# A change to a kernel

A Trainium2 kernel in raw Bass. Each change is traced through the code before it is run; then its result is given, and at the end why.

## The inputs

From the reference program:

~~~python
kernel_name = 'mk_gnn_ffn_d1_gnn_r8_0d09bc'
_drawn_inputs = setup_inputs
def setup_inputs(seed: int=0):
    np.random.seed(seed)
    _w = jnp.asarray
    def _rec_inputs():
        import jax
        import jax.numpy as jnp
        _gk = jax.random.key(seed)
        x = -0.000125 + 0.9999 * jax.random.normal(jax.random.fold_in(_gk, 1), (8192, 512), jnp.float32)
        src = jax.random.randint(jax.random.fold_in(_gk, 2), (131072,), 0, 8192, jnp.int32)
        dst = jax.random.randint(jax.random.fold_in(_gk, 3), (131072,), 0, 8192, jnp.int32)
        _o = jnp.argsort(dst, stable=True)
        src = src[_o]
        dst = dst[_o]
        edge_weight = jax.random.uniform(jax.random.fold_in(_gk, 12), (131072,), jnp.float32, 0.0, 0.999998)
        return (x, src, dst, edge_weight)
    x, src, dst, edge_weight = _rec_inputs()
    def _L0_gnn_setup():
        import jax, jax.numpy as jnp
        import numpy as np
        N_NODES = 8192
        N_EDGES = 65536
        FEAT_DIM = 512
        EMBED_DIM = 512
        key = jax.random.key(seed)
        k1, k2, k3, k4, k5 = jax.random.split(key, 5)
        x = jax.random.normal(k1, (N_NODES, FEAT_DIM), dtype=jnp.float32)
        limit = float(np.sqrt(6.0 / (EMBED_DIM + FEAT_DIM)))
        weight = jax.random.uniform(k2, (EMBED_DIM, FEAT_DIM), dtype=jnp.float32, minval=-limit, maxval=limit)
        row = jax.random.randint(k3, (N_EDGES,), 0, N_NODES, dtype=jnp.int64)
        col = jax.random.randint(k4, (N_EDGES,), 0, N_NODES, dtype=jnp.int64)
        vals = jax.random.uniform(k5, (N_EDGES,), dtype=jnp.float32)
        return {'x': x, 'weight': weight, 'row': row, 'col': col, 'vals': vals}
    _L0_gnn_all = _L0_gnn_setup()
    _L0_gnn_in = {k: v for k, v in _L0_gnn_all.items() if k in ('weight',)}
    del _L0_gnn_all
    def _L0_ffn_setup():
        import jax, jax.numpy as jnp
        import numpy as np
        MARK_AX = 0
        OP_MUL = 1
        OPCODE_BASE = 2
        ALU_LO, ALU_HI = (64, 80)
        AX_CARRY_LO, AX_CARRY_HI = (96, 112)
        OUTPUT_LO, OUTPUT_HI = (128, 144)
        NIB_A, NIB_B, RESULT, OP_START = (0, 1, 2, 3)
        GE_DIM = 160
        N_POS = 8
        N_LAYERS = 7
        OPCODE = 27
        def _decode_nibble(x16):
            return jnp.argmax(x16 > 0.5, axis=-1).astype(x16.dtype)
        key = jax.random.key(seed)
        k1, k2, k3 = jax.random.split(key, 3)
        x_bd = jax.random.uniform(k1, (4, 1024, 512), dtype=jnp.float32)
        W = jax.random.normal(k2, (N_LAYERS, GE_DIM, GE_DIM), dtype=jnp.float32) * 0.05
        b = jax.random.normal(k3, (N_LAYERS, GE_DIM), dtype=jnp.float32) * 0.01
        return {'x_bd': x_bd, 'W': W, 'b': b}
    _L0_ffn_all = _L0_ffn_setup()
    _L0_ffn_in = {k: v for k, v in _L0_ffn_all.items() if k in ('W', 'b')}
    del _L0_ffn_all
    return {'x': x, 'src': src, 'dst': dst, 'edge_weight': edge_weight, 'L0_gnn_weight': _L0_gnn_in['weight'], 'L0_ffn_W': _L0_ffn_in['W'], 'L0_ffn_b': _L0_ffn_in['b']}
def setup_inputs(seed=0):
    import zlib
    import numpy as np
    out = dict(_drawn_inputs(seed))
    spreads = {}
    factors = {}
    for name, (base, spread) in spreads.items():
        noise = np.random.default_rng([zlib.crc32(name.encode()), seed]).standard_normal(out[name].shape)
        drawn = base * np.exp(spread * noise) if base else spread * noise
        out[name] = jnp.asarray(drawn.astype(out[name].dtype))
    for name, factor in factors.items():
        out[name] = (out[name] * factor).astype(out[name].dtype)
    return out
~~~

## The kernel

This version passes the check below. Parts that the changes do not touch are left out, as marked.

~~~python
from contextlib import ExitStack
from itertools import chain, islice
import concourse.bass as bass
from concourse import mybir
F32 = mybir.dt.float32
I32 = mybir.dt.int32
I16 = mybir.dt.int16
BF16 = mybir.dt.bfloat16
ALU = mybir.AluOpType
ACT = mybir.ActivationFunctionType
AX_X = mybir.AxisListType.X
def gnn_ffn(nc, x, src, dst, edge_weight, gnn_w, ffn_w, ffn_b, out):
    P = 128
    N, D = x.shape
    E = src.shape[0]
    T = N // P
    KD = D // P
    PARTS = 4
    NC = E // (P * PARTS)
    NS = NC + T - 1
    NSP = NC + T
    AHEAD = 8
    MORE = 2 * AHEAD
# ... lines 24 to 36 left out
    L, G = ffn_w.shape[0], ffn_w.shape[1]
    GH = G // 2
    GP = 96
    LH = L - 2
    NT = 4
    QUARTERS = 4
    QT = T // QUARTERS
# ... lines 44 to 50 stand in the diff
    IN_A, IN_B, IN_OP, RESULT = 0, 1, 3 + 27, 2
    NIB0, OUT0 = 64, 128
    EPS = 1e-5
    MAGIC = float(3 << 22)
    assert N == 1 << KEY and 1 << QB == NC * P and NC + T < D and T == 64 and 32 * PARTS <= P
    def sort_slots():
# ... lines 57 to 86 left out
    def plan():
# ... lines 88 to 93 left out
        for g in range(2):
            for at, (what, _, _) in enumerate(SORT_SLOTS):
# ... lines 96 to 104 left out
                    is_open = True
                elif what != "rest":
                    is_open = False
                vector += vector_times.get(what, 0.0)
                inverts.append(0)
                while b < LOADS and (vector > start + (b * LT + 1) * tile or what in ON_TENSOR and b <= n // LT):
# ... lines 111 to 116 stand in the diff
        left = [(g, slot) for g in range(1, PARTS) for slot in SORT_SLOTS[HEAD if g == 1 else 0:]]
        def share(what):
            return {"keys": 1.0, "weights": 1.0, "turned": 1.2, "flip": 0.4, "rest": 0.5}.get(what, 0.7)
        shares = [share(what) for _, (what, _, _) in left]
        room = ((PARTS - 1) * NS - LAST_STEPS) / sum(shares)
        found, at = [0] * (PARTS * NS), 0.0
        for (g, _), of_one in zip(left, shares):
# ... lines 124 to 128 left out
    ctx = ExitStack()
    with ctx:
        def sb(name, shape, dt=F32):
            return ctx.enter_context(nc.sbuf_tensor(name, shape, dt))
        def sem(name):
            return ctx.enter_context(nc.semaphore(name))
        h_dram = nc.dram_tensor("h_rows", [N, D], F32, kind="Internal").ap()
        x1 = sb("x1", [P, T, D])
        EARLY = 2 * LH * 2 * GP + 4 * GP + 4 * 2 * GS
        AT_S = RING * D
        AT_EARLY = AT_S + SR * P
        AT_IOTA = AT_EARLY + EARLY
        AT_DATA = AT_IOTA + N // 2
# ... lines 142 to 145 left out
        def carver(start, end):
            at = [start]
            def carve(n, dt=F32):
                at[0] += n
                assert at[0] <= end, (at[0], end)
                v = region[:, at[0] - n:at[0]]
                return v if dt == F32 else v.bitcast(dt)
            return carve
        carve = carver(0, AT_IOTA)
# ... lines 155 to 161 left out
        carve = carver(AT_EARLY, AT_IOTA)
        all_fwT = carve(2 * LH * 2 * GP)[0:GP, :]
        fwT = all_fwT.rearrange("p (h l e) -> p h l e", h=2, l=LH)
        all_fw_in = carve(4 * GP)[0:GP, :]
        fw_in = all_fw_in.rearrange("p (s e) -> p s e", s=2)
        act_f = carve(4 * 2 * GS)[0:GP, :].rearrange("p (b h n) -> p b h n", b=2, h=2)
# ... lines 168 to 176 stand in the diff
        swaps = [rest[:, i * NC // 2:(i + 1) * NC // 2].bitcast(I32) for i in range(2)]
        low_kept = rest[:, NC:NC + NC // 2]
        below = low_kept
        over = rest[0:T, 0:NSP]
        carve = carver(AT_TAB, REGION)
        tile_of = carve(NSP).bitcast(I32)
        chunk_end = carve(NC).bitcast(I32)
# ... lines 184 to 195 stand in the diff
        f_val = carve(QT * 4).rearrange("p (t g) -> p t g", t=QT)
        marked = carve(T)
        place = carve(T)
        all_sd = carve(T)
        all_rstd = carve(T)
        all_mean = carve(T)
# ... lines 202 to 214 stand in the diff
        filled = carve(1)[0:1, :]
# ... lines 216 to 221 stand in the diff
        ones = sb("ones", [P, P])
        part_i = sb("part_i", [P, 1], I32)
        part_f = sb("part_f", [P, 1])
        odd_i = sb("odd_i", [P, 1], I32)
        odd_sign = sb("odd_sign", [P, 2])
        top_f = sb("top_f", [P, NC // P])
# ... lines 228 to 231 left out
        eps = sb("eps", [P, 1])
# ... lines 233 to 237 left out
        all_sum, all_sq = x_sum, x_sq
        neg_mean = sb("neg_mean", [P, 1])
        rev = sb("rev", [P, 64])
        bias = sb("bias", [GP, 2, L - 1])
        fw_out = sb("fw_out", [GP, 2])
        b_out = sb("b_out", [1, 1])
        psum = ctx.enter_context(nc.psum_tensor("psum", [P, 8 * D], F32))
        banks = psum[:, 0:AGG * D].rearrange("p (t f) -> p t f", t=AGG)
# ... lines 246 to 251 stand in the diff
        s_w = sem("w_loaded")
        s_edge = [[sem(f"{what}_loaded{g}") for what in ("src", "dst", "weight")] for g in range(PARTS)]
        s_x = [sem(f"x_loaded{i}") for i in range(LOADS)]
        s_const = sem("constants")
        s_v = sem("vector_steps")
        s_sort = [sem(f"sort_steps{g}") for g in range(PARTS)]
        s_turn_k = [sem(f"keys_turned_psum{g}") for g in range(PARTS)]
        s_turn_w = [sem(f"weights_turned_psum{g}") for g in range(PARTS)]
        s_key_in = [sem(f"keys_turned{g}") for g in range(PARTS)]
        s_wgt_in = [sem(f"weights_turned{g}") for g in range(PARTS)]
        s_index = sem("parts_indexed")
        s_fin = [sem(f"staircase_steps{g}") for g in range(PARTS)]
        s_stair = [sem(f"staircase_sums{g}") for g in range(PARTS)]
# ... lines 265 to 274 left out
        s_op = sem("spreads_ready")
        s_done = sem("steps_summed")
        s_seed = sem("banks_seeded")
        s_agg = sem("tiles_added")
        s_x1 = sem("x1_ready")
        s_fw, s_win, s_fb = sem("ffn_w_loaded"), sem("ffn_in_loaded"), sem("ffn_b_loaded")
        s_fz = sem("ffn_in_cleared")
        s_fwt, s_fwe = sem("ffn_w_transposed"), sem("ffn_w_evacuated")
        s_ev = sem("tile_steps")
        s_norm = sem("normalise_steps")
        s_gain = sem("gain_and_shift_ready")
        s_alldev = sem("all_deviations")
        s_seq = sem("place_steps")
        s_y = sem("outputs_but_one_hots")
        s_ln = sem("feature_steps")
        s_mark = sem("marks_ready")
        s_rank2 = sem("quarter_ranked")
        s_place = sem("quarter_placed")
# ... lines 293 to 295 left out
        s_fs = [sem(f"layer_half{h}_summed") for h in range(2)]
        s_fa = [sem(f"layer_half{h}_ready") for h in range(2)]
        s_res = sem("results_summed")
        s_rese = sem("results_read")
        s_quarter = sem("quarter_answered")
        s_sp = sem("answers_spread")
        s_spe = sem("answers_picked")
# ... lines 303 to 310 left out
        def at_least(eng, semaphore, value):
            if not (isinstance(value, int) and value == 0):
                eng.wait_ge(semaphore, value)
        def ranges(g, i):
            first, last = max(0, i - NC + 1), min(T - 1, i)
# ... lines 316 to 323 left out
        def progress(turn):
            steps = turns = buffer = 0
            for what, _, _ in SORT_SLOTS:
                if what == "turn":
                    if turns == turn:
                        break
                    turns += 1
# ... lines 331 to 347 stand in the diff
                for to, given, done_by in zip((src_f[g].bitcast(I32), dst_i[g], weight[g]), (src, dst, edge_weight), s_edge[g]):
                    sp.dma_start(to, given.rearrange("(g p t) -> g p t", g=PARTS, p=P)[g]).then_inc(done_by, 16)
            def load_x(i):
                n = T // LOADS
                sp.dma_start(x1[:, i * n:(i + 1) * n, :],
                             x[i * n * P:(i + 1) * n * P, :].rearrange("(t p) f -> p t f", p=P)).then_inc(s_x[i], 16)
# ... lines 354 to 365 left out
            def load_ffn():
                sp.wait_ge(s_fz, 4)
                for h in range(2):
                    sp.dma_start(fw_load[:, h, :, :], ffn_w[1:L - 1, h * GH:(h + 1) * GH, :].rearrange("l e d -> e l d")
                                 ).then_inc(s_fw, 16)
                    yield
                with nc.allow_non_contiguous_dma(reason="columns of the first layer, and the biases: a few hundred words"):
# ... lines 373 to 377 left out
                    for h in range(2):
                        e = slice(h * GH, (h + 1) * GH)
                        sp.dma_start(bias[0:GH, h, :], ffn_b[0:L - 1, e].rearrange("l e -> e l")).then_inc(s_fb, 16)
# ... lines 381 to 384 left out
                    sp.dma_start(b_out[:, :], ffn_b[L - 1:L, RESULT:RESULT + 1]).then_inc(s_fb, 16)
# ... lines 386 to 390 left out
            def free(c):
# ... lines 392 to 397 left out
                sp.wait_ge(s_done, ended[0])
# ... lines 399 to 408 left out
            def store_hots(h):
                for k in range(h * (QT // NH), (h + 1) * (QT // NH)):
                    t = slice(k * NH, (k + 1) * NH)
                    sp.wait_ge(s_hot, k + 1)
                    sp.dma_start(out_v[:, t, 0:late], x1[:, t, 0:late]).then_inc(s_out, 16)
            for h in range(QUARTERS):
                t = slice(h * QT, (h + 1) * QT)
                sp.wait_ge(s_y, (h + 1) * QT)
                sp.dma_start(out_v[:, t, late:D], x1[:, t, late:D]).then_inc(s_out, 16)
# ... lines 418 to 420 left out
            sp.wait_ge(s_out, 16 * (QUARTERS + T // NH))
        @block.gpsimd
        def _(pool):
            pool.iota(iota_p[:, :], [[1, P]], base=0, channel_multiplier=0,
                      allow_small_or_imprecise_dtypes=True).then_inc(s_const, 1)
            pool.iota(part_i[:, :], [[0, 1]], base=0, channel_multiplier=1).then_inc(s_const, 1)
            pool.iota(iota_n, [[1, N]], base=0, channel_multiplier=0,
                      allow_small_or_imprecise_dtypes=True).then_inc(s_const, 1)
            pool.memset(ones[:, :], 1.0).then_inc(s_const, 1)
# ... lines 430 to 438 left out
            for c in range(CH):
                g, i = divmod(c, NC)
                if c >= RING:
                    pool.wait_ge(s_free, c - RING + 1)
                if i == 0:
                    pool.wait_ge(s_index, g + 1)
                pool.indirect_dma_start(
                    gathered[:, (c + 1) % RING, :], None, h_dram,
                    bass.IndirectOffsetOnAxis(ap=dst_i[g][:, i:i + 1], axis=0),
# ... lines 448 to 455 stand in the diff
        @block.scalar
        def _(act):
            act.preload_act_table(ACT.Sqrt)
            act.wait_ge(s_w, 16)
            sums = [0]
            def row_sum(a, func, bias, into):
                if sums[0] > 1:
                    act.wait_ge(s_sum, sums[0] - 1)
                act.activation(junk[:, sums[0] % 2, :], a, func, bias=bias, accum_out=into).then_inc(s_sum, 1)
# ... lines 465 to 468 left out
            act.activation(w_sum[:, KD:2 * KD], w_sum[:, 0:KD], ACT.Copy, scale=-1.0 / D).then_inc(s_wmean, 1)
# ... lines 470 to 483 left out
            def x_deviations(b):
                act.wait_ge(s_sum, sums[0])
                act.activation(x_sd[:, b * LT:(b + 1) * LT], x_sq[:, b * LT:(b + 1) * LT], ACT.Sqrt, bias=eps[:, 0:1],
                               scale=1.0 / D).then_inc(s_sd, 1)
            def w_out(k):
                act.wait_ge(s_wtr, k + 1)
                act.activation(wT[:, k, :], bank(k), ACT.Copy).then_inc(s_wev, 1)
# ... lines 491 to 496 left out
            def h_rows_out(n):
# ... lines 498 to 502 left out
                act.activation(h_out[:, n % 4, :], bank(n % 4), ACT.Copy, scale=x_rstd[:, n:n + 1]).then_inc(s_hev, 1)
            turned_out = [0, 0]
            def turn_out(g):
# ... lines 506 to 509 left out
                act.activation(keys[buffer], turned_keys, ACT.Copy).then_inc(s_key_in[g], 1)
                act.wait_ge(s_turn_w[g], turn + 1)
                act.activation(weight[g], turned_weights, ACT.Copy).then_inc(s_wgt_in[g], 1)
# ... lines 513 to 552 left out
            def seed(u):
                if u >= AGG:
                    act.wait_ge(s_agg, u - AGG + 1)
                act.activation(bank((u + 1) % AGG), x1[:, u % T, :], ACT.Copy).then_inc(s_seed, 1)
# ... lines 557 to 561 left out
            for u in range(PARTS * T):
# ... lines 563 to 569 left out
                act.wait_ge(s_done, ended[0])
                if g < PARTS - 1:
                    act.activation(x1[:, n, :], bank((u + 1) % AGG), ACT.Copy).then_inc(s_agg, 1)
                else:
                    act.activation(x1[:, n, :], bank((u + 1) % AGG), ACT.Copy, accum_out=all_sum[:, n:n + 1]).then_inc(s_agg, 1)
                if u + AGG < PARTS * T:
                    seed(u + AGG)
                if g == PARTS - 1:
                    act.wait_ge(s_agg, u + 1)
                    if n:
                        act.wait_ge(s_ev, 2 * n)
                    act.activation(neg_mean[:, :], all_sum[:, n:n + 1], ACT.Copy, scale=-1.0 / D).then_inc(s_ev, 1)
# ... lines 582 to 597 stand in the diff
            def pack_tiles(h, g):
                act.wait_ge(s_place, h + 1)
                act.reg_load(base, starts[0:1, h, g * NT:(g + 1) * NT])
                act.wait_ge(s_pk, h * GROUPS + g + 1)
                for i in range(NT):
                    b = act.snap(base[i], min_val=0, max_val=SLOTS)
# ... lines 604 to 606 left out
            def layers_of_pass(between):
                for l in range(L - 1):
                    act.reg_add(layers, layers, 1)
                    for e in range(2):
                        act.wait_ge(s_fs[e], layers)
                        act.activation(act_f[:, l % 2, e, :], bank(2 * (l % 2) + e)[0:GP, 0:2 * GS], ACT.Relu,
                                       bias=bias[:, e, l:l + 1]).then_inc(s_fa[e], 1)
# ... lines 614 to 618 left out
            for h in range(QUARTERS):
                act.wait_ge(s_place, h + 1)
# ... lines 621 to 632 left out
        def _(dve):
            steps = [0]
            def step(ins):
                steps[0] += 1
                ins.then_inc(s_v, 1)
# ... lines 638 to 644 left out
            def sort_edges(g):
                done = turns = now = half = 0
# ... lines 647 to 651 left out
                for what, k, j in SORT_SLOTS:
# ... lines 653 to 662 left out
                    elif what == "flip":
                        a = keys[now]
                        dve.wait_ge(s_sort[g], done)
                        if k == 1:
                            v = a.rearrange("p (b q) -> p b q", q=4)[:, :, 2:4]
                            dve.tensor_scalar(v, v, -1.0, None, ALU.mult).then_inc(s_sort[g], 1)
# ... lines 669 to 708 left out
                    elif what == "turned":
                        turns += 1
                        if turns > (TURNS, HEAD_TURNS, 0, 0)[g]:
# ... lines 712 to 714 left out
                            dve.tensor_copy(weight[g], turned_weights).then_inc(s_wgt_in[g], 1)
                        dve.wait_ge(s_key_in[g], turns)
                    elif what == "index":
                        dve.wait_ge(s_sort[g], done)
                        dve.tensor_scalar(dst_i[g], keys[now].bitcast(I32), N - 1, None, ALU.bitwise_and
                                          ).then_inc(s_index, 1)
                    elif what == "source":
# ... lines 722 to 724 left out
                        dve.tensor_copy(src_f[g], src_i).then_inc(s_fin[g], 1)
# ... lines 726 to 746 left out
                    elif what == "rows":
# ... lines 748 to 751 left out
                        dve.scalar_tensor_tensor(chunk_end[r, :], turned_weights[r, :], float(g * NS + 1),
                                                 iota_n[r, 0:NC], ALU.add, ALU.add).then_inc(s_tab, 1)
# ... lines 754 to 757 left out
            def invert(b):
                dve.wait_ge(s_sd, b + 1)
                dve.reciprocal(x_rstd[:, b * LT:(b + 1) * LT], x_sd[:, b * LT:(b + 1) * LT]).then_inc(s_rstd, 1)
# ... lines 761 to 771 left out
            walk = counters(dve, *[f"dve_tile{k}" for k in range(MORE)])
            minus_tile, of_step = counters(dve, "dve_minus_tile", "dve_chunk")
            def build(g, i):
# ... lines 775 to 779 left out
                tile = dve.snap(walk[i % MORE], **of_tile)
                chunk = dve.snap(of_step, **of_chunk)
                slot = g * NS + i
                if slot >= SR:
                    dve.wait_ge(s_done, slot + 1 - SR)
                dve.scalar_tensor_tensor(spread[:, slot % SR, :], iota_n[:, bass.ds((tile - (g * T + 1)) * P, P)],
# ... lines 786 to 791 stand in the diff
            following = chain(second, *[sort_edges(g) for g in range(2, PARTS)])
            for at, slots in enumerate(slots_with_steps()):
# ... lines 794 to 852 stand in the diff
                    t = slice(h * QT + g * NT, h * QT + (g + 1) * NT)
                    dve.tensor_tensor(slot_hot[:, g * NT:(g + 1) * NT, :],
                                      iota_p[:, :].unsqueeze(1).to_broadcast([P, NT, P]),
                                      place[:, t].unsqueeze(2).to_broadcast([P, NT, P]), ALU.is_equal
                                      ).then_inc(s_hotf, 1)
            pass_no, = counters(dve, "results_wanted")
            def answers(h):
                def one_pass(slots):
# ... lines 861 to 867 left out
                    dve.memset(f_res[:, 1, 0:1], 0.0).then_inc(s_rese, 1)
# ... lines 869 to 875 left out
                dve.memset(f_res[:, 1, 1:2], 0.0).then_inc(s_quarter, 1)
            def add_hots(h):
                for half in range(QT // NH):
                    k = h * (QT // NH) + half
                    t = slice(k * NH, (k + 1) * NH)
                    for g in range(NH // NT):
                        dve.wait_ge(s_sp, k * (NH // NT) + g + 1)
                        for i in range(NT):
                            n = k * NH + g * NT + i
                            last = dve.scalar_tensor_tensor(junk_b[:, i * P:(i + 1) * P], iota_p[:, :], place[:, n:n + 1],
                                                            bank(6)[:, i * P:(i + 1) * P], ALU.is_equal, ALU.mult,
                                                            accum_out=f_both[:, g * NT + i:g * NT + i + 1])
                        last.then_inc(s_spe, 1)
                    dve.wait_ge(s_spe, (k + 1) * (NH // NT))
# ... lines 890 to 894 left out
                    done(dve.tensor_tensor(hot.rearrange("p t s j -> p (t s) j"),
                                           iota_p[:, 0:16].unsqueeze(1).to_broadcast([P, 2 * NH, 16]),
                                           f_pair.rearrange("p t s -> p (t s)").unsqueeze(2).to_broadcast([P, 2 * NH, 16]),
                                           ALU.is_equal))
                    done(dve.tensor_tensor(hot.rearrange("p t s j -> p t (s j)"), hot.rearrange("p t s j -> p t (s j)"),
                                           f_twice[:, :].unsqueeze(2).to_broadcast([P, NH, 32]), ALU.mult))
                    dve.wait_ge(s_y, (k + 1) * NH)
# ... lines 902 to 920 stand in the diff
        def _(pe):
            pe.wait_ge(s_const, 5)
            def turn_w():
                pe.wait_ge(s_wc, KD)
                for k in range(KD):
                    for j in range(KD):
                        last = pe.transpose(bank(k)[:, j * P:(j + 1) * P], w_load[:, j, k * P:(k + 1) * P], ident[:, :])
                    last.then_inc(s_wtr, 1)
            def turn_x(n):
# ... lines 930 to 933 left out
                for k in range(KD):
                    last = pe.transpose(bank(XT_BANK + n % 2)[:, k * P:(k + 1) * P], x1[:, n, k * P:(k + 1) * P], ident[:, :])
                last.then_inc(s_tr, 1)
            def multiply(n):
# ... lines 938 to 942 left out
                for k in range(KD):
                    last = pe.matmul(bank(n % 4), xT[:, n % 2, k, :], wT[:, k, :], start=(k == 0), stop=(k == KD - 1))
                last.then_inc(s_mm, 1)
            def turn_edges(g, turn):
# ... lines 947 to 950 left out
                for b in range(NC // P):
                    last = pe.transpose(bank(KEY_BANK)[:, b * P:(b + 1) * P], keys[buffer][:, b * P:(b + 1) * P], ident[:, :])
                last.then_inc(s_turn_k[g], 1)
# ... lines 954 to 956 left out
                for b in range(NC // P):
                    last = pe.transpose(bank(WEIGHT_BANK)[:, b * P:(b + 1) * P], weight[g][:, b * P:(b + 1) * P], ident[:, :])
                last.then_inc(s_turn_w[g], 1)
            def turn_maxima(g):
                steps, buffer = progress(TURNS)
                pe.wait_ge(s_sort[g], steps)
                for b in range(NC // P):
                    last = pe.transpose(bank(KEY_BANK)[:, b * P:(b + 1) * P], keys[buffer][:, b * P:(b + 1) * P], ident[:, :])
                last.then_inc(s_stair[g], 1)
            def sum_counts(g):
# ... lines 967 to 971 left out
                for b in range(blocks):
                    last = pe.matmul(counted[0:T, T:T + 1], below[:, b * T:(b + 1) * T], ones[:, 0:1],
                                     start=(b == 0), stop=(b == blocks - 1))
                last.then_inc(s_stair[g], 1)
# ... lines 976 to 995 left out
            turn_w()
            for n in range(T):
                if 0 < n < T - 1:
                    turn_x(n + 1)
                multiply(n)
# ... lines 1001 to 1006 stand in the diff
            def add_step(g, i):
                if i == 0:
                    pe.wait_ge(s_tab, g + 1)
                if i % MORE == 0:
                    pe.reg_load(walk, tile_of[row_of(g), i:i + MORE])
                tile = walk[i % MORE]
# ... lines 1013 to 1017 left out
                pe.wait_ge(s_op, slot + 1)
                pe.wait_ge(s_landed, chunk_wanted)
                pe.wait_ge(s_seed, tile_wanted)
                pe.matmul(banks[:, bass.ds(pe.snap(tile_wanted) % AGG, 1), :].rearrange("p t f -> p (t f)"),
                          spread[:, slot % SR, :],
                          gathered[:, bass.ds(pe.snap(chunk_wanted) % RING, 1), :].rearrange("p s f -> p (s f)"),
                          start=False, stop=True, skip_group_check=True).then_inc(s_done, 1)
            following = chain.from_iterable(((g, what) for what, _, _ in SORT_SLOTS[HEAD if g == 1 else 0:])
                                            for g in range(1, PARTS))
            for at, slots in enumerate(slots_with_steps()):
# ... lines 1028 to 1055 stand in the diff
                if k >= 2:
                    pe.wait_ge(s_pke, (k - 1) * NT)
                for i in range(NT):
                    last = pe.matmul(bank(5 + 2 * (g % 2))[0:5, i * P:(i + 1) * P], f_in[:, k * NT + i, :],
# ... lines 1060 to 1070 stand in the diff
            def one_pass(slots, between):
# ... lines 1072 to 1091 stand in the diff
                for d in range(2):
                    pe.wait_ge(s_fa[d], layers)
                pe.wait_ge(s_rese, pass_no)
                for d in range(2):
# ... lines 1096 to 1113 stand in the diff
                one_pass(slice(0, GS), between)
                pe.reg_load(go, active[0:1, h, 1:2])
                with pe.If_ne(go, 0):
                    with pe.Fori(1, PASSES) as g:
                        pe.reg_load(go, active[0:1, h, bass.ds(g, 1)])
                        with pe.If_ne(go, 0):
# ... lines 1120 to 1141 left out
~~~

## The check

Each version is built for the chip and then run in the instruction-level simulator with its race detector on. The run must end, and the outputs must be finite and agree with the reference within bounds. A version can fail by a data race, a semaphore race, a deadlock, NaN or inf, wrong values, a read of memory that it has not written, or a refusal by the build. The simulator fills memory that was never written with NaN and refuses most reads of bytes that still belong to an earlier tile. The race detector takes semaphore waits and drains, with what follows from them, as order. Queue order serves between TensorE's matmuls and transposes, except in the row-tile case below; on another engine it does not order a compute instruction's write after an earlier compute instruction's read, whatever the distance. It also counts as data races, when nothing orders them, two engines on one PSUM bank and 32-partition quadrant, reads included; two matmuls from different row tiles of one tiling mode into one bank and quadrant; and two Pool instructions in which different Q7 cores both read or both write the same 16 partitions, the cores being counted from each operand's start partition. A wait on an engine's compute instruction covers its earlier compute instructions. Most reads of SBUF or PSUM bytes last written under another tensor's name are refused, padding included.

## Change 1, to the kernel above

~~~diff
--- before.py
+++ after.py
@@ -44,7 +44,8 @@
     SLOTS = QT * P
     GROUPS = QT // NT
     NH = 8
-    FIRST_PACK = 2
+    FIRST_PACK = 1
+    FIRST_SPREAD = 2
     GS = 216
     PASSES = -(-SLOTS // GS)
     MARK_AX, OP_MUL, OPVAL = 0, 1, 2 + 27
@@ -111,6 +112,13 @@
                     inverts[-1], b = inverts[-1] + 1, b + 1
         inverts[-1] += LOADS - b
         return behind, inverts, head
+    LAST = (PARTS - 1) * NS
+    TURN_LAYER = [LAST + 20 + 20 * l for l in range(L - 2)]
+    READ_LAYER = [at + 10 for at in TURN_LAYER]
+    PREPARE = [LAST + NC + (h + 1) * QT for h in range(QUARTERS - 1)]
+    RANK = [PREPARE[0] + 12, PREPARE[1] + 14]
+    PLACE = [at + 14 for at in RANK]
+    assert READ_LAYER[-1] < PREPARE[0] and PLACE[0] < RANK[1] and PLACE[1] < PARTS * NS
     BEHIND_TILE, INVERTS, HEAD = plan()
     HEAD_TURNS = sum(what == "turn" for what, _, _ in SORT_SLOTS[:HEAD])
     def slots_with_steps():
@@ -168,9 +176,8 @@
         fw_load = act_f.rearrange("p b h n -> p (b h n)")[0:GH, 0:2 * LH * G].rearrange("p (h l d) -> p h l d", h=2, l=LH)
         iota_n = region[:, AT_IOTA:AT_DATA].bitcast(I16)
         carve = carver(AT_DATA, AT_SORT)
-        dst_i = [carve(NC, I32) for _ in range(PARTS)]
-        src_f = [carve(NC) for _ in range(PARTS)]
-        weight = [carve(NC) for _ in range(PARTS)]
+        parts = [(carve(NC, I32), carve(NC), carve(NC)) for _ in range(PARTS)]
+        dst_i, src_f, weight = ([part[i] for part in parts] for i in range(3))
         carve = carver(AT_SORT, AT_TAB)
         keys = [carve(NC), carve(NC)]
         rest = carve(NC + NC // 2)
@@ -184,12 +191,14 @@
         tile_end = carve(T).bitcast(I32)
         carve = carver(0, AT_EARLY)
         slot_hot = carve(QT * P).rearrange("p (t n) -> p t n", t=QT)
-        nib = carve(QT * 64).rearrange("p (t j) -> p t j", t=QT)
         hot = carve(NH * 2 * 16).rearrange("p (t s j) -> p t s j", t=NH, s=2)
         f_twice = carve(NH)
         f_both = carve(NH)
         f_both_i = carve(3 * NH, I32).rearrange("p (s t) -> p s t", s=3)
         f_pair = carve(2 * NH).rearrange("p (t s) -> p t s", t=NH)
+        junk_b = carve(D // 2).bitcast(BF16)
+        carve = carver(AT_DATA, AT_DATA + 3 * (PARTS - 1) * NC)
+        nib = carve(QT * 64).rearrange("p (t j) -> p t j", t=QT)
         picks = carve(3 * QT).rearrange("p (t c) -> p t c", t=QT)
         mark_axis = carve(QT).rearrange("p (t c) -> p t c", t=QT)
         f_top = carve(QT * 4).rearrange("p (t g) -> p t g", t=QT)
@@ -202,13 +211,6 @@
         gain = carve(T)
         shift = carve(T)
         f_in = carve(T * 5).rearrange("p (t c) -> p t c", t=T)
-        junk_b = carve(D // 2).bitcast(BF16)
-        carve = carver(AT_IOTA, AT_DATA)
-        wide = max(SLOTS + P, PASSES * GS)
-        both = carve(wide)
-        packed = both[0:GP, :]
-        f_res = both[GP:GP + 1, 0:4 * GS].rearrange("p (s n) -> p s n", s=2)
-        answer = carve(wide // 2)[0:1, :].bitcast(BF16)
         upto = carve(QT + 1)[0:1, :]
         starts = carve(QUARTERS * (QT + 4), I32)[0:1, :].rearrange("p (h n) -> p h n", h=QUARTERS)
         alone = carve(QUARTERS, I32)[0:1, :]
@@ -216,6 +218,12 @@
         active = carve(QUARTERS * PASSES, I32)[0:1, :].rearrange("p (h n) -> p h n", h=QUARTERS)
         zero_row = carve(QT)[0:1, :]
         ones_b = carve(P // 2)[0:1, :].bitcast(BF16)
+        carve = carver(AT_IOTA, AT_DATA)
+        wide = max(SLOTS + P, PASSES * GS)
+        both = carve(wide)
+        packed = both[0:GP, :]
+        f_res = both[GP:GP + 1, 0:4 * GS].rearrange("p (s n) -> p s n", s=2)
+        answer = carve(wide // 2)[0:1, :].bitcast(BF16)
         iota_p = sb("iota_p", [P, P])
         ident = sb("ident", [P, P])
         before = sb("before", [P, P])
@@ -246,6 +254,10 @@
         def bank(i, n=1):
             return psum[:, i * D:(i + n) * D]
         XT_BANK, LOW_BANK, KEY_BANK, WEIGHT_BANK = 4, 4, 6, 7
+        def ranks(h):
+            return bank(7)[:, 0:2 * QT] if h < len(RANK) else bank(6)[:, 0:2 * QT]
+        def turned_layer(l):
+            return bank(5 + l % 2)[0:GH, 0:2 * G]
         turned_keys = bank(KEY_BANK)[:, 0:NC]
         turned_weights = bank(WEIGHT_BANK)[:, 0:NC]
         counted = bank(WEIGHT_BANK)[:, NC:NC + T + 1]
@@ -331,17 +343,6 @@
                 steps += SORT_STEPS.get(what, 0)
                 buffer ^= what == "weights"
             return steps, buffer
-        def normalise(eng, h):
-            t = slice(h * QT, (h + 1) * QT)
-            def wide(a, n):
-                return a[:, t].unsqueeze(2).to_broadcast([P, QT, n])
-            eng.tensor_tensor(nib, x1[:, t, NIB0:NIB0 + 64], wide(all_mean, 64), ALU.subtract)
-            eng.tensor_tensor(picks[:, :, 0:2], x1[:, t, MARK_AX:MARK_AX + 2], wide(all_mean, 2), ALU.subtract)
-            eng.tensor_tensor(picks[:, :, 2:3], x1[:, t, OPVAL:OPVAL + 1], wide(all_mean, 1), ALU.subtract
-                              ).then_inc(s_norm, 1)
-            eng.wait_ge(s_norm, 2 * h + 1)
-            eng.tensor_tensor(picks, picks, wide(all_rstd, 3), ALU.mult)
-            eng.tensor_tensor(nib, nib, wide(all_rstd, 64), ALU.mult).then_inc(s_norm, 1)
         @block.sync
         def _(sp):
             def load_edges(g):
@@ -448,8 +449,6 @@
                 ).then_inc(s_gat[c % RING], 16)
             for h in range(QUARTERS):
                 pool.wait_ge(s_mark, h + 1)
-                if h + 1 < QUARTERS:
-                    normalise(pool, h + 1)
                 for n in range(h * QT, (h + 1) * QT):
                     pool.tensor_scalar(x1[:, n, :], x1[:, n, :], gain[:, n:n + 1], shift[:, n:n + 1],
                                        ALU.mult, ALU.add).then_inc(s_y, 1)
@@ -582,16 +581,12 @@
                     act.wait_ge(s_ev, 2 * n + 1)
                     act.activation(bank(LOW_BANK), x1[:, n, :], ACT.Square, bias=neg_mean[:, 0:1],
                                    accum_out=all_sq[:, n:n + 1]).then_inc(s_ev, 1)
-            act.wait_ge(s_ev, 2 * T)
+                    if n % QT == QT - 1:
+                        quarter = slice(n + 1 - QT, n + 1)
+                        act.wait_ge(s_ev, 2 * n + 2)
+                        act.activation(all_sd[:, quarter], all_sq[:, quarter], ACT.Sqrt, bias=eps[:, 0:1], scale=1.0 / D
+                                       ).then_inc(s_alldev, 1)
             go, = counters(act, "act_live")
-            act.activation(all_sd[:, :], all_sq[:, :], ACT.Sqrt, bias=eps[:, 0:1], scale=1.0 / D).then_inc(s_alldev, 1)
-            act.wait_ge(s_fwt, 1)
-            for l in range(LH):
-                for h in range(2):
-                    last = act.activation(fwT[0:GH, h, l, :].rearrange("p (s e) -> p s e", s=2)[:, :, 0:GH],
-                                          psum[0:GH, l * D + h * G:l * D + (h + 1) * G].rearrange("p (s e) -> p s e", s=2),
-                                          ACT.Copy)
-                last.then_inc(s_fwe, 1)
             act.wait_ge(s_fb, 16 * 5)
             base = [ctx.enter_context(act.register(f"abase{i}")) for i in range(NT)]
             layers, single = counters(act, "layers_wanted", "act_alone")
@@ -786,6 +781,79 @@
                                          src_f[g][:, bass.ds(chunk - (g * NC + 1), 1)],
                                          weight[g][:, bass.ds(chunk - (g * NC + 1), 1)].to_broadcast([P, P]),
                                          ALU.is_equal, ALU.mult).then_inc(s_op, 1)
+            def read_layer(l):
+                dve.wait_ge(s_fz, 4)
+                dve.wait_ge(s_fwt, l + 1)
+                dve.tensor_copy(fwT[0:GH, :, l, :].rearrange("p h (s e) -> p h s e", s=2)[:, :, :, 0:GH],
+                                turned_layer(l).rearrange("p (h s e) -> p h s e", h=2, s=2)).then_inc(s_fwe, 1)
+            seq = [0]
+            def done(ins):
+                seq[0] += 1
+                ins.then_inc(s_seq, 1)
+                dve.wait_ge(s_seq, seq[0])
+            def prepare(h):
+                t = slice(h * QT, (h + 1) * QT)
+                def wide(a, n):
+                    return a[:, t].unsqueeze(2).to_broadcast([P, QT, n])
+                dve.wait_ge(s_alldev, h + 1)
+                dve.tensor_scalar(all_mean[:, t], all_sum[:, t], 1.0 / D, None, ALU.mult).then_inc(s_gain, 1)
+                dve.reciprocal(all_rstd[:, t], all_sd[:, t]).then_inc(s_gain, 1)
+                yield
+                dve.wait_ge(s_gain, 4 * h + 2)
+                dve.tensor_scalar(gain[:, t], all_rstd[:, t], 1.0, None, ALU.add).then_inc(s_gain, 1)
+                dve.scalar_tensor_tensor(shift[:, t], all_mean[:, t], -1.0, all_rstd[:, t], ALU.mult, ALU.mult
+                                         ).then_inc(s_gain, 1)
+                yield
+                dve.tensor_tensor(nib, x1[:, t, NIB0:NIB0 + 64], wide(all_mean, 64), ALU.subtract)
+                yield
+                dve.tensor_tensor(picks[:, :, 0:2], x1[:, t, MARK_AX:MARK_AX + 2], wide(all_mean, 2), ALU.subtract)
+                dve.tensor_tensor(picks[:, :, 2:3], x1[:, t, OPVAL:OPVAL + 1], wide(all_mean, 1), ALU.subtract
+                                  ).then_inc(s_norm, 1)
+                dve.wait_ge(s_norm, 2 * h + 1)
+                dve.tensor_tensor(picks, picks, wide(all_rstd, 3), ALU.mult)
+                yield
+                dve.tensor_tensor(nib, nib, wide(all_rstd, 64), ALU.mult).then_inc(s_norm, 1)
+                yield
+                dve.wait_ge(s_norm, 2 * h + 2)
+                dve.tensor_scalar(mark_axis, picks[:, :, 0:1], 0.5, None, ALU.is_ge)
+                done(dve.scalar_tensor_tensor(nib, nib, 0.5, rev[:, :].unsqueeze(1).to_broadcast([P, QT, 64]),
+                                              ALU.is_gt, ALU.mult))
+                yield
+                dve.scalar_tensor_tensor(marked[:, t].unsqueeze(2), picks[:, :, 1:2], 0.5, mark_axis, ALU.is_ge, ALU.mult)
+                dve.tensor_copy(f_in[:, t, 4:5], picks[:, :, 2:3])
+                done(dve.tensor_reduce(f_top, nib.rearrange("p t (g j) -> p t g j", g=4), AX_X, ALU.max))
+                yield
+                done(dve.tensor_scalar(f_val, f_top, -1.0, 16.0, ALU.mult, ALU.add))
+                dve.wait_ge(s_gain, 4 * h + 4)
+                dve.scalar_tensor_tensor(f_in[:, t, 0:4], f_top, 0.0, f_val, ALU.is_gt, ALU.mult).then_inc(s_mark, 1)
+                dve.wait_ge(s_mark, h + 1)
+            def place_quarter(h):
+                t = slice(h * QT, (h + 1) * QT)
+                dve.wait_ge(s_rank2, h + 1)
+                done(dve.scalar_tensor_tensor(place[:, t], ranks(h)[:, 0:QT], 1.0, marked[:, t], ALU.add, ALU.mult))
+                done(dve.tensor_scalar(place[:, t], place[:, t], -1.0, None, ALU.add))
+                done(dve.tensor_tensor_scan(upto[:, 1:QT + 1], ranks(h)[0:1, QT:2 * QT], zero_row[:, :], 0.0, ALU.add, ALU.add))
+                done(dve.tensor_copy(starts[:, h, 0:QT + 1], upto[:, :]))
+                done(dve.tensor_scalar(filled[:, :], upto[:, QT:QT + 1], 1.0 / GS, None, ALU.mult))
+                dve.tensor_scalar(alone[:, h:h + 1], filled[:, :], 1.0, None, ALU.is_le)
+                dve.tensor_scalar(active[:, h, :], iota_p[0:1, 0:PASSES], filled[:, 0:1], None, ALU.is_lt
+                                  ).then_inc(s_place, 1)
+                dve.wait_ge(s_place, h + 1)
+            prepared = [prepare(h) for h in range(QUARTERS)]
+            def beside_last_walk(at):
+                for l in range(LH):
+                    if at == READ_LAYER[l]:
+                        read_layer(l)
+                if at == PREPARE[0]:
+                    dve.memset(zero_row[:, :], 0.0)
+                    dve.memset(ones_b[:, :], 1.0)
+                    done(dve.memset(upto[:, :], 0.0))
+                for h in range(len(PREPARE)):
+                    if at >= PREPARE[h]:
+                        next(prepared[h], None)
+                for h in range(len(PLACE)):
+                    if at == PLACE[h]:
+                        place_quarter(h)
             dve.wait_ge(s_mm, T)
             for u in range(4):
                 dve.wait_ge(s_hst[u], 16 * (T // 4))
@@ -794,59 +862,23 @@
                 build(*divmod(at, NS))
                 for _ in range(slots):
                     next(following)
+                if at >= LAST:
+                    beside_last_walk(at)
                 if at == SR:
                     for cleared in (all_fwT, all_fw_in, bias.rearrange("p h l -> p (h l)"), fw_out[:, :]):
                         dve.memset(cleared, 0.0).then_inc(s_fz, 1)
             go, = counters(dve, "dve_live")
-            dve.wait_ge(s_ev, 2 * T)
+            dve.wait_ge(s_op, PARTS * NS)
+            dve.memset(f_res[:, 1, 0:1], 0.0).then_inc(s_rese, 1)
+            dve.wait_ge(s_rese, 1)
             for cleared in (packed, answer):
-                dve.memset(cleared, 0.0)
-            dve.memset(zero_row[:, :], 0.0)
-            dve.memset(upto[:, :], 0.0).then_inc(s_rese, 1)
-            dve.memset(ones_b[:, :], 1.0).then_inc(s_x1, 1)
-            dve.wait_ge(s_x1, 1)
-            seq = [0]
-            def done(ins):
-                seq[0] += 1
-                ins.then_inc(s_seq, 1)
-                dve.wait_ge(s_seq, seq[0])
-            dve.wait_ge(s_alldev, 1)
-            dve.tensor_scalar(all_mean[:, :], all_sum[:, :], 1.0 / D, None, ALU.mult)
-            dve.reciprocal(all_rstd[:, :], all_sd[:, :]).then_inc(s_ev, 1)
-            dve.wait_ge(s_ev, 2 * T + 1)
-            dve.tensor_scalar(gain[:, :], all_rstd[:, :], 1.0, None, ALU.add).then_inc(s_gain, 1)
-            dve.scalar_tensor_tensor(shift[:, :], all_mean[:, :], -1.0, all_rstd[:, :], ALU.mult, ALU.mult
-                                     ).then_inc(s_gain, 1)
-            dve.wait_ge(s_gain, 2)
+                dve.memset(cleared, 0.0).then_inc(s_x1, 1)
+            dve.wait_ge(s_x1, 2)
             feature_steps, = counters(dve, "feature_steps_wanted")
             def again(ins):
                 ins.then_inc(s_ln, 1)
                 dve.reg_add(feature_steps, feature_steps, 1)
                 dve.wait_ge(s_ln, feature_steps)
-            def find_features(h):
-                t = slice(h * QT, (h + 1) * QT)
-                dve.wait_ge(s_norm, 2 * h + 2)
-                dve.tensor_scalar(mark_axis, picks[:, :, 0:1], 0.5, None, ALU.is_ge)
-                done(dve.scalar_tensor_tensor(nib, nib, 0.5, rev[:, :].unsqueeze(1).to_broadcast([P, QT, 64]),
-                                              ALU.is_gt, ALU.mult))
-                dve.scalar_tensor_tensor(marked[:, t].unsqueeze(2), picks[:, :, 1:2], 0.5, mark_axis, ALU.is_ge, ALU.mult)
-                dve.tensor_copy(f_in[:, t, 4:5], picks[:, :, 2:3])
-                done(dve.tensor_reduce(f_top, nib.rearrange("p t (g j) -> p t g j", g=4), AX_X, ALU.max))
-                done(dve.tensor_scalar(f_val, f_top, -1.0, 16.0, ALU.mult, ALU.add))
-                dve.scalar_tensor_tensor(f_in[:, t, 0:4], f_top, 0.0, f_val, ALU.is_gt, ALU.mult).then_inc(s_mark, 1)
-                dve.wait_ge(s_mark, h + 1)
-            def place_quarter(h):
-                t = slice(h * QT, (h + 1) * QT)
-                dve.wait_ge(s_rank2, h + 1)
-                done(dve.scalar_tensor_tensor(place[:, t], bank(7)[:, 0:QT], 1.0, marked[:, t], ALU.add, ALU.mult))
-                done(dve.tensor_scalar(place[:, t], place[:, t], -1.0, None, ALU.add))
-                done(dve.tensor_tensor_scan(upto[:, 1:QT + 1], bank(7)[0:1, QT:2 * QT], zero_row[:, :], 0.0, ALU.add, ALU.add))
-                done(dve.tensor_copy(starts[:, h, 0:QT + 1], upto[:, :]))
-                done(dve.tensor_scalar(filled[:, :], upto[:, QT:QT + 1], 1.0 / GS, None, ALU.mult))
-                dve.tensor_scalar(alone[:, h:h + 1], filled[:, :], 1.0, None, ALU.is_le)
-                dve.tensor_scalar(active[:, h, :], iota_p[0:1, 0:PASSES], filled[:, 0:1], None, ALU.is_lt
-                                  ).then_inc(s_place, 1)
-                dve.wait_ge(s_place, h + 1)
             def slot_hots(h):
                 at_least(dve, s_pk, h * GROUPS)
                 for g in range(GROUPS):
@@ -902,19 +934,18 @@
                     dve.tensor_tensor(x1[:, t, OUT0:OUT0 + 32], x1[:, t, OUT0:OUT0 + 32],
                                       hot.rearrange("p t s j -> p t (s j)"), ALU.add).then_inc(s_hot, 1)
                     dve.wait_ge(s_hot, k + 1)
-            normalise(dve, 0)
-            find_features(0)
-            place_quarter(0)
+            dve.wait_ge(s_done, PARTS * NS)
             slot_hots(0)
-            find_features(1)
             for h in range(QUARTERS):
                 if h + 1 < QUARTERS:
-                    place_quarter(h + 1)
                     slot_hots(h + 1)
+                if h == 0:
+                    for _ in chain(*prepared[len(PREPARE) - 1:]):
+                        pass
+                if h + len(PLACE) < QUARTERS:
+                    place_quarter(h + len(PLACE))
                 if h:
                     add_hots(h - 1)
-                if h + 2 < QUARTERS:
-                    find_features(h + 2)
                 answers(h)
             add_hots(QUARTERS - 1)
         @block.tensor
@@ -1001,6 +1032,23 @@
                 for tile, g, what in BEHIND_TILE:
                     if tile == n:
                         of_sort(g, what)
+            def turn_layer(l):
+                pe.wait_ge(s_fw, 32)
+                if l >= 2:
+                    pe.wait_ge(s_fwe, l - 1)
+                for d in range(2):
+                    for e in range(2):
+                        o = d * G + e * GH
+                        last = pe.transpose(turned_layer(l)[:, o:o + GH], fw_load[:, e, l, d * GH:(d + 1) * GH],
+                                            ident[0:GH, 0:GH])
+                last.then_inc(s_fwt, 1)
+            def rank_quarter(h):
+                t = slice(h * QT, (h + 1) * QT)
+                pe.wait_ge(s_mark, h + 1)
+                if h:
+                    pe.wait_ge(s_place, h)
+                pe.matmul(ranks(h)[:, 0:QT], before[:, :], marked[:, t], start=True, stop=True)
+                pe.matmul(ranks(h)[:, QT:2 * QT], ones[:, :], marked[:, t], start=True, stop=True).then_inc(s_rank2, 1)
             walk = counters(pe, *[f"pe_tile{k}" for k in range(MORE)])
             minus_tile, chunk, tile_wanted, chunk_wanted = counters(
                 pe, "minus_tile", "chunk", "tile_wanted", "chunk_wanted")
@@ -1028,28 +1076,21 @@
                 add_step(*divmod(at, NS))
                 for of_part, what in islice(following, slots):
                     of_sort(of_part, what)
+                for l in range(LH):
+                    if at == TURN_LAYER[l]:
+                        turn_layer(l)
+                for h in range(len(RANK)):
+                    if at == RANK[h]:
+                        rank_quarter(h)
             assert turned == [TURNS] * PARTS
             go, = counters(pe, "pe_live")
-            pe.wait_ge(s_x1, 1)
-            pe.wait_ge(s_fw, 32)
-            for l in range(LH):
-                for d in range(2):
-                    for e in range(2):
-                        o = l * D + d * G + e * GH
-                        last = pe.transpose(psum[0:GH, o:o + GH], fw_load[:, e, l, d * GH:(d + 1) * GH],
-                                            ident[0:GH, 0:GH])
-            last.then_inc(s_fwt, 1)
+            pe.wait_ge(s_x1, 2)
+            pe.wait_ge(s_fwe, LH)
             pe.wait_ge(s_win, 16 * 12)
             pe.wait_ge(s_fb, 16 * 5)
-            base = [ctx.enter_context(pe.register(f"pbase{i}")) for i in range(NT)]
+            base = walk
+            assert len(base) == QT
             layers, pass_no, single = counters(pe, "layers_done", "passes_done", "pe_alone")
-            def rank_quarter(h):
-                t = slice(h * QT, (h + 1) * QT)
-                pe.wait_ge(s_mark, h + 1)
-                if h:
-                    pe.wait_ge(s_place, h)
-                pe.matmul(bank(7)[:, 0:QT], before[:, :], marked[:, t], start=True, stop=True)
-                pe.matmul(bank(7)[:, QT:2 * QT], ones[:, :], marked[:, t], start=True, stop=True).then_inc(s_rank2, 1)
             def pack_tiles(h, g):
                 k = h * GROUPS + g
                 pe.wait_ge(s_hotf, k + 1)
@@ -1060,11 +1101,13 @@
                                      slot_hot[:, g * NT + i, :], start=True, stop=True)
                 last.then_inc(s_pk, 1)
             def spread_tiles(h, g):
+                if g == 0:
+                    pe.reg_load(base, starts[0:1, h, 0:QT])
+                    pe.wait_ge(s_place, min(QUARTERS, h + 2 + len(RANK)))
                 pe.wait_ge(s_quarter, h + 1)
-                pe.reg_load(base, starts[0:1, h, g * NT:(g + 1) * NT])
                 at_least(pe, s_spe, h * GROUPS + g)
                 for i in range(NT):
-                    b = pe.snap(base[i], min_val=0, max_val=SLOTS)
+                    b = pe.snap(base[g * NT + i], min_val=0, max_val=SLOTS)
                     last = pe.matmul(bank(6)[:, i * P:(i + 1) * P], ones_b[:, :], answer[:, bass.ds(b, P)],
                                      start=True, stop=True)
                 last.then_inc(s_sp, 1)
@@ -1072,20 +1115,22 @@
                 for l in range(L - 1):
                     if l:
                         pe.reg_add(layers, layers, 1)
-                    for e in range(2):
-                        to = bank(2 * (l % 2) + e)[0:GP, 0:2 * GS]
-                        rows = slice(e * GP, (e + 1) * GP)
-                        if l == 0:
+                    to = [bank(2 * (l % 2) + e)[0:GP, 0:2 * GS] for e in range(2)]
+                    rows = [slice(e * GP, (e + 1) * GP) for e in range(2)]
+                    if l == 0:
+                        for e in range(2):
                             for s in range(2):
-                                last = pe.matmul(to[:, s * GS:(s + 1) * GS], fw_in[:, s, rows], packed[:, slots],
+                                last = pe.matmul(to[e][:, s * GS:(s + 1) * GS], fw_in[:, s, rows[e]], packed[:, slots],
                                                  start=True, stop=True)
-                        else:
-                            for d in range(2):
-                                if e == 0:
-                                    pe.wait_ge(s_fa[d], layers)
-                                last = pe.matmul(to, fwT[:, d, l - 1, rows], act_f[:, (l - 1) % 2, d, :],
+                            last.then_inc(s_fs[e], 1)
+                    else:
+                        for d in range(2):
+                            pe.wait_ge(s_fa[d], layers)
+                            for e in range(2):
+                                last = pe.matmul(to[e], fwT[:, d, l - 1, rows[e]], act_f[:, (l - 1) % 2, d, :],
                                                  start=(d == 0), stop=(d == 1))
-                        last.then_inc(s_fs[e], 1)
+                                if d == 1:
+                                    last.then_inc(s_fs[e], 1)
                     between(l)
                 pe.reg_add(layers, layers, 1)
                 pe.reg_add(pass_no, pass_no, 1)
@@ -1096,18 +1141,18 @@
                     last = pe.matmul(bank(4)[0:1, 0:2 * GS], fw_out[:, d:d + 1], act_f[:, (L - 2) % 2, d, :],
                                      start=(d == 0), stop=(d == 1))
                 last.then_inc(s_res, 1)
-            rank_quarter(0)
             for g in range(GROUPS):
                 pack_tiles(0, g)
+            pe.wait_ge(s_ev, 2 * T)
             for h in range(QUARTERS):
-                pe.wait_ge(s_fwe, LH)
                 pe.wait_ge(s_pke, (h + 1) * QT)
                 pe.reg_load(single, alone[0:1, h:h + 1])
                 def between(l):
-                    if l == 0 and h + 1 < QUARTERS:
-                        rank_quarter(h + 1)
-                    if h and 0 <= l - FIRST_PACK < GROUPS:
-                        spread_tiles(h - 1, l - FIRST_PACK)
+                    if l == 0 and h + len(RANK) < QUARTERS:
+                        at_least(pe, s_spe, max(0, h - 1) * GROUPS)
+                        rank_quarter(h + len(RANK))
+                    if h and 0 <= l - FIRST_SPREAD < GROUPS:
+                        spread_tiles(h - 1, l - FIRST_SPREAD)
                     if h + 1 < QUARTERS and 0 <= l - FIRST_PACK < GROUPS:
                         with pe.If_ne(single, 0):
                             pack_tiles(h + 1, l - FIRST_PACK)
~~~

### Trace

1. Hunks in order.
   - `FIRST_PACK` becomes 1 and `FIRST_SPREAD = 2` is added.
   - Step tables are added. With NC=256, T=64, NS=319, L=7, QT=16: `LAST`=957, `TURN_LAYER`=977,997,1017,1037,1057, `READ_LAYER`=987..1067, `PREPARE`=1229,1245,1261, `RANK`=1241,1259, `PLACE`=1255,1273.
   - Edge data is carved part by part. `nib` through `ones_b` move onto parts 0-2, `junk_b` moves within the ring, and the iota area keeps `both` and `answer`.
   - `ranks(h)` uses bank 7 for h<2, else bank 6; `turned_layer(l)` uses banks 5 and 6.
   - `normalise` leaves Pool. ACT takes `all_sd` per quarter and loses the layer evacuation, which goes to DVE.
   - DVE gains `read_layer`, `prepare` and `place_quarter` beside the last walk; the code after the walk is reordered.
   - PE transposes and ranks inside the walk, reuses `walk` as `base`, and swaps the d and e loops.

2. Build checks. The assert needs 1067<1229, 1255<1259 and 1273<1276; all hold. The carve over parts 0-2 has 9*256=2304 words. It takes 1024+48+16+64+64=1216, then seven [P,64] arrays to 1664, `f_in` 320 to 1984, `upto` 17, `starts` 80, `alone` 4, `filled` 1, `active` 40, `zero_row` 16, `ones_b` 64, giving 2206. The iota area is 4096 words; 2176+1088=3264 fit. `assert len(base) == QT`: MORE=16=QT.

3. Are parts 0-2 dead when overwritten? The first writer is ACT on `all_sd`, words 1408-1471, inside weight[1] (1280-1535). ACT has waited on `s_done` for tile 15 of part 3; PE's step waited on `s_op`, so the part 1 builds have finished reading. DVE's writes begin at step 1229, after `dve.wait_ge(s_done, slot + 1 - SR)`. Part 2 ended at step 956; `dst_i` was read by gathers that PE saw through `s_landed` before `s_done`. SR's value is not printed, but a ring of under 270 slots suffices, and builds from step 957 on use part 3 only (words from 2304). The overlays are ordered.

4. Does `prepare(0)` at 1229 wait on something DVE has yet to build? It needs `s_alldev` 1, hence tile 15 ended. The staircase has step = chunk + tile, so tile 15 ends by 255+15=270, global 1227, already built. Quarter 1 ends by 286 (1243) before 1245; quarter 2 by 302 (1259) before 1261. ACT increments `s_alldev` after `act.wait_ge(s_ev, 2 * n + 2)`, and nothing there depends on later DVE work. That is not a cycle.

5. Stages of `prepare`. Eight `next` calls finish quarter 0 at 1236, quarter 1 at 1252 and quarter 2 at 1268. `s_gain` rises by 2 in stage one; stage two waits 4h+2 and raises it to 4h+4, which is awaited before `s_mark`. So Pool's read of `gain` and `shift` is covered. Subtractions end with `s_norm` 2h+1 and products with 2h+2; both are waited. `nib` of quarter 1 is first written at 1247, after quarter 0's reduction was waited by `done`. Pool's write of quarter 0 in `x1` follows `s_mark` 1, hence DVE's reads and ACT's `Square`; seeds for those tiles came earlier. No unordered pair remains.

6. Layer transposes. PE at 977 waits `s_fw` 32. Where sp advances `load_ffn` is left out; the printed generator only needs `s_fz` 4, which DVE gives after step SR, so no deadlock is shown. Layer 0 goes to bank 5, layer 1 to bank 6; layer 2 waits `s_fwe` 1, so bank 5 is read first; layer 4 waits 3. DVE at 987 needs `s_fwt` 1, produced after PE step 977, already built. The copy is [80,2,2,80] on both sides, and o=d*G+e*GH matches "(h s e)". Keys' bank 6 is idle: sorting ends before `LAST`, and PE at 957 waits `s_tab` 4. ACT's `Square` uses bank 4. By the Trainium skill's PSUM page the collision unit is bank and quadrant, so these stay apart.

7. ACT lost `act.wait_ge(s_fwt, 1)`. What now keeps Relu from overwriting `fw_load`, which shares `act_f`? Relu waits `s_fs`, PE sends it after `pe.wait_ge(s_fwe, LH)`, and DVE sends that after `s_fwt`. `fwT` is cleared before `read_layer` by its `s_fz` wait, and PE's read follows `s_fwe` 5.

8. Ranks in the walk. PE at 1241 waits `s_mark` 1 (DVE 1236); DVE at 1255 waits `s_rank2` 1; PE at 1259 waits `s_mark` 2 (1252) and `s_place` 1 (1255); DVE at 1273 waits `s_rank2` 2. Every wait points backwards. `start=True` in bank 7 clears bits only there, as the PSUM page says of a zero region, so the seeded aggregation banks keep theirs.

9. After the walk. `dve.wait_ge(s_op, PARTS * NS)` ends the reads of `iota_n` before `f_res`, `packed` and `answer` are cleared. `s_rese` still starts at 1 for pass 1. `slot_hot` overlays the ring, and `dve.wait_ge(s_done, PARTS * NS)` closes it. PE packs into banks 5 and 7 after `s_x1` 2, which follows `place_quarter(1)` and all `read_layer` copies. Layer banks 0-3 and result bank 4 are first touched after `pe.wait_ge(s_ev, 2 * T)`.

10. Quarter loop, for a cycle. h=0: DVE issues `slot_hots(1)` once `s_pk` is 4, finishes `prepare(3)`, then `place_quarter(2)` waits `s_rank2` 3. PE's layer 0 hook ranks quarter 2 with `s_mark` 3 and `s_place` 2, both without DVE's later work. h=1: `slot_hots(2)` waits `s_pk` 8, from the preceding quarter; PE ranks quarter 3, DVE places it, then `add_hots(0)` waits for spreads, which PE starts at l=2. h=2 and 3 rank nothing. ACT's packing of quarter 3 needs `s_place` 4, given at h=1 before `answers(1)`. With `single` zero, packing moves after the passes and the same waits hold.

11. Bank 6 is now shared by ranks 2 and 3 and spreads. Could spread(0,0) overwrite rank 3 before DVE reads it? `pe.wait_ge(s_place, min(QUARTERS, h + 2 + len(RANK)))` gives 4, closing it. The new `at_least(pe, s_spe, ...)` is 0 at h=0 and 1, but no spread precedes either rank. `reg_load(base, starts...)` stands before that wait; for h=0 the rank of quarter 3 already waited `s_place` 3, and for quarters 2 and 3 the wait for 4 passed earlier. Spread hooks run l=2..5, four groups; pack hooks 1..4.

12. Swapped layer loops. e=1,d=0 now writes its bank after only `s_fa[0]`. Does ACT still read that bank's layer l-2? ACT issued that read before half 0 of layer l-1, and the wait covers earlier ACT instructions. The two open groups are in different banks, so neither `start` clears the other. Each e increments `s_fs[e]` on its d==1 matmul.

13. No fault found. The riskiest access is rank 3 against the spreads in bank 6, closed by the `s_place` wait for 4; next is the overlay on parts 0-2, closed by `s_done` in `build`. The remaining doubt is the unprinted placement of `load_ffn` against PE's earlier `s_fw` wait. The forecast is a pass.

Verdict before the run: it passes the check (chance of passing: 82 in 100).

### Result

The version passed the check. It also gave the right result on a Trainium2 chip.

## Why change 1 passed

A near version failed with a data race:

~~~text
PsumBankConflict: PSUM bank conflict (core 0): PE WRITE(psum) and the earlier DVE READ(psum) both use PSUM bank 4, partitions 0-31, and nothing orders them: the earlier instruction is DVE instruction #4337 and engine PE is only synchronized with DVE instructions through #4318.
[cut]
~~~

From that version to this one:

~~~diff
--- before.py
+++ after.py
@@ -256,5 +256,5 @@
         XT_BANK, LOW_BANK, KEY_BANK, WEIGHT_BANK = 4, 4, 6, 7
         def ranks(h):
-            return bank(7)[:, 0:2 * QT] if h < len(RANK) else bank(4)[:, 2 * GS:2 * GS + 2 * QT]
+            return bank(7)[:, 0:2 * QT] if h < len(RANK) else bank(6)[:, 0:2 * QT]
         def turned_layer(l):
             return bank(5 + l % 2)[0:GH, 0:2 * G]
@@ -1104,4 +1104,5 @@
                 if g == 0:
                     pe.reg_load(base, starts[0:1, h, 0:QT])
+                    pe.wait_ge(s_place, min(QUARTERS, h + 2 + len(RANK)))
                 pe.wait_ge(s_quarter, h + 1)
                 at_least(pe, s_spe, h * GROUPS + g)
@@ -1149,4 +1150,5 @@
                 def between(l):
                     if l == 0 and h + len(RANK) < QUARTERS:
+                        at_least(pe, s_spe, max(0, h - 1) * GROUPS)
                         rank_quarter(h + len(RANK))
                     if h and 0 <= l - FIRST_SPREAD < GROUPS:
~~~

The risk is the PSUM bank that ranks 2 and 3 borrow after the walk. Here `ranks(h)` returns `bank(6)[:, 0:2 * QT]`. The printed passes write bank 6 otherwise only through spreads, and `pe.wait_ge(s_place, min(QUARTERS, h + 2 + len(RANK)))`, which is 4 for the first spread, holds these until DVE has placed quarter 3. Rank 3 itself waits `s_place` 3.

The near version put these ranks in bank 4, columns 432 to 463. Each pass also ends with a matmul into `bank(4)[0:1, 0:2 * GS]`, columns 0 to 431. Its waits, `s_fa` and `s_rese`, do not cover `place_quarter(2)`. The columns differ, but the check and the PSUM page both count bank and 32-partition quadrant.

The message gives bank 4, partitions 0-31, a DVE read and a PE write; it does not name the lines. Likely the read is the `tensor_tensor_scan` on partition 0: after the last `slot_hots(1)` instruction, `prepare(3)` has 16 and the scan is third in `place_quarter(2)`, 19 in all, as from #4318 to #4337 if waits are not counted. A second pair may have been bare too: `answers(0)`, whose left-out lines presumably read the results in bank 4, against rank 3's write, whose printed waits do not cover `answers(0)`.

The trace in hindsight. Step 11 weighed what the move to bank 6 brings: spreads against rank 3, closed by the wait for 4. In the near version these ranks shared no bank with the spreads, so the missing wait was not its fault; bank 4 was. The near version's bank 4 reuse was not weighed; step 9 only places "result bank 4" after `s_ev`.

Step 3 is false at "`all_sd`, words 1408-1471". Recounted, `marked` starts at 1216, `place` at 1280, so `all_sd` is 1344-1407. It still lies in weight[1], 1280-1535, so the conclusion holds. "The first writer is ACT" is not shown either: DVE's memsets of `zero_row`, `ones_b` and `upto` at step 1229 stand before its wait for `s_alldev`; the step's argument for DVE's writes covers them.

Steps 6 and 13 rested on the left-out placement of `load_ffn`, and step 3 on the unprinted SR; the pass settles both doubts for the simulator, and the chip run gave the right result.

To carry over. When a small PSUM result moves to another bank, list every writer and reader of that bank and 32-partition quadrant, disjoint columns included, and find the wait that orders each pair of engines.
